# A change to a kernel

A Trainium2 kernel in raw Bass. Each change is traced through the code before it is run; then its result is given, and at the end why.

## The inputs

From the reference program:

~~~python
kernel_name = 'mk_decoder_preln_d2_seqx_r8_05be36'
~~~

The reference program's inputs, by name, type and shape:

~~~text
x: float32 [16, 64, 256]
ctx_1024: float32 [16, 64, 128]
mask_BxS2_bf1: bool [16, 64]
L0_attn_W_in: float32 [1280, 256]
L0_attn_W_dt: float32 [512, 128]
L0_attn_b_dt: float32 [512]
L0_attn_conv_w: float32 [512, 1, 4]
L0_attn_conv_b: float32 [512]
L0_attn_A_log: float32 [512, 16]
L0_attn_D_param: float32 [512]
L0_attn_W_out: float32 [256, 512]
L0_xattn_Wq: float32 [256, 2048]
L0_xattn_Wk: float32 [128, 2048]
L0_xattn_Wv: float32 [128, 2048]
L0_xattn_Wo: float32 [2048, 256]
L0_xattn_gq: float32 [128]
L0_xattn_gk: float32 [128]
L0_ffn_w_router: float32 [2, 256]
L0_ffn_w_fc: float32 [2, 1024, 256]
L0_ffn_w_proj: float32 [2, 256, 1024]
L1_attn_Wqkv: float32 [768, 256]
L1_attn_b_qkv: float32 [768]
L1_attn_Wout: float32 [256, 256]
L1_attn_b_out: float32 [256]
L1_xattn_Wq: float32 [256, 2048]
L1_xattn_Wk: float32 [128, 1024]
L1_xattn_Wv: float32 [128, 1024]
L1_xattn_Wo: float32 [2048, 256]
L1_ffn_w_gate: float32 [1024, 256]
L1_ffn_w_up: float32 [1024, 256]
L1_ffn_w_down: float32 [256, 1024]
~~~

## The kernel

This version passes the check below. Parts that the changes do not touch are left out, as marked.

~~~python
from contextlib import ExitStack
import concourse.bass as bass
from concourse import mybir
F32 = mybir.dt.float32
BF16 = mybir.dt.bfloat16
U8 = mybir.dt.uint8
ALU = mybir.AluOpType
ACT = mybir.ActivationFunctionType
AX = mybir.AxisListType
B, S, D = 16, 64, 256
TOK = B * S
NT = TOK // 128
KH = D // 128
HALF = TOK // 2
# ... lines 15 to 17 left out
CD, HD, NH = 128, 128, 16
# ... lines 19 to 26 left out
QSCALE = float(HD) ** -0.5
# ... lines 28 to 30 left out
        self.sem, self.n = sem, 0
# ... lines 32 to 35 left out
def work_turns(order):
    seen, turns = {"act": 0, "dve": 0}, {}
    for w, (job, by) in enumerate(order):
        seen[by] += 1
        turns[job] = (w, by, seen[by])
    return turns
def program(nc, io, out):
    ctx = ExitStack()
    with ctx:
        def sb(name, shape, dt=F32):
            return ctx.enter_context(nc.sbuf_tensor(name, shape, dt))
        sems = {}
        def sem(name):
            if name not in sems:
                sems[name] = ctx.enter_context(nc.semaphore(name))
            return sems[name]
        ident = sb("ident", [128, 128])
# ... lines 53 to 57 left out
        xn = sb("xn", [128, NT, D])
        xnT = sb("xnT", [128, KH, TOK])
        ctxT = sb("ctxT", [128, TOK])
        ctxn = sb("ctxn", [128, NT, CD])
# ... lines 62 to 68 stand in the diff
        qkb = sb("qkb", [128, 4])
        ps = ctx.enter_context(nc.psum_tensor("ps", [128, 8, 512], F32))
        region = {"A": sb("region_a", [128, 48 * 256]), "B": sb("region_b", [128, 48 * 256]),
                  "C": sb("region_c", [128, 64 * 256])}
        def view(name, kb, shape, dt=F32, rows=128):
            size = 4 if dt == F32 else 2 if dt == BF16 else 1
            n = 1
            for d in shape:
                n *= d
            a = int(kb * 256)
            words = n * size // 4
            v = region[name][0:rows, a:a + words]
            if dt != F32:
                v = v.bitcast(dt)
            if len(shape) == 2:
                v = v.rearrange("p (a b) -> p a b", b=shape[1])
            if len(shape) == 3:
                v = v.rearrange("p (a b c) -> p a b c", b=shape[1], c=shape[2])
# ... lines 87 to 93 stand in the diff
        m_wout = view("B", 16, [NK, D])
        m_sb = view("B", 20, [2, TOK], BF16, 96)
        m_sc = view("B", 24, [4, TOK], BF16, 96)
        m_part = [view("B", 32 + 2 * i, [TOK], BF16) for i in range(3)]
# ... lines 98 to 108 left out
        wq = view("A", 0, [KH, NH * HD])
        wk = view("A", 16, [NH * HD])
# ... lines 111 to 115 left out
        wo1 = view("A", 24, [NH, D])
        wvo = view("C", 0, [NH, D])
# ... lines 118 to 134 stand in the diff
        f_leaky = [view("C", 4 + 2 * i, [HALF]) for i in range(2)]
        f_act = [view("C", 8 + 2 * i, [HALF]) for i in range(4)]
        f_router = view("C", 60, [KH, 2])
        a_wqkv = view("B", 32, [KH, 3 * D])
        a_wout = view("B", 38, [KH, D])
        a_bias = view("A", 40, [NH, S])
        a_bv = view("A", 44, [D])
        a_bo = view("A", 45, [D])
        a_q = view("C", 0, [KH, TOK])
        a_k = view("C", 8, [KH, TOK])
        a_v = view("C", 16, [NT, D])
# ... lines 146 to 151 stand in the diff
        t_up_q = t_wq[1].rearrange("p (k n) -> p k n", k=KH)
        t_down_q = t_wq[2].rearrange("p (k n) -> p k n", k=HB)
# ... lines 154 to 161 left out
        def tiles2(a):
            return ps[:, a, :].rearrange("p (t n) -> p t n", t=2)
        def pair(a):
            return ps[:, a:a + 2, :].rearrange("p a n -> p (a n)")
        def spread(col8):
            return col8.unsqueeze(2).to_broadcast([128, NT, S])
        def head_order(layer):
# ... lines 169 to 193 stand in the diff
                              (a_log, "a_log"), (mpar, "mpar"), (head_mask, "head_mask")):
                load(dst[:], io[name], "ld_const")
            load(small[:, 3:5], io["g"], "ld_const")
            load(qkb[:, :], io["a_bqk"], "ld_const")
# ... lines 198 to 205 left out
            for k in range(-1, NK):
                sp.wait_ge(sem("m_parts"), k + 2)
                if k < 0:
# ... lines 209 to 211 left out
                    sp.wait_ge(sem("ld_sb"), 96)
                else:
                    if k > 0:
                        sp.wait_ge(sem("m_c"), DST * k)
# ... lines 216 to 239 stand in the diff
            sp.wait_ge(sem("st_out"), 16 * NT)
        @block.gpsimd
        def _(pool):
            step = Counted(sem("pool_step"))
            for h in range(NH):
# ... lines 245 to 247 left out
                pool.tensor_scalar(a_qm[h % 2], a_q[:, h // 8, :], head_mask[:, h % 8:h % 8 + 1], None,
                                   ALU.mult).then_inc(sem("a_qm"), 1)
            pool.wait_ge(sem("t_ws"), 1)
            for i in range(3):
# ... lines 252 to 255 left out
                pool.tensor_scalar(t_wq[i], t_w[i], MAGIC, None, ALU.subtract).then_inc(sem("t_wq"), 1)
        @block.scalar
        def _(act):
            step = Counted(sem("act_step"))
            def after(ins):
# ... lines 261 to 269 stand in the diff
                        act.activation(xnT[:, :, 256 * g:256 * g + 256], tiles2(g), ACT.Copy)\
                            .then_inc(sem("ln_T"), 1)
# ... lines 272 to 274 left out
            act.wait_ge(sem("ready"), 1)
            norm_rows(0)
            act.wait_ge(sem("ld_const"), 160)
            act.activation(a_log[:, :, :], a_log[:, :, :], ACT.Exp).then_inc(sem("m_aexp"), 1)
            def split(bank, rows):
                p0, p1 = m_part[0][0:rows], m_part[1][0:rows]
                act.activation(p0, pair(bank)[0:rows], ACT.Copy).then_inc(sem("m_p0"), 1)
            for k in range(NK):
                base = 6 + 4 * (k - 1) if k else 0
                if k == 0:
                    act.wait_ge(sem("m_proj"), 1)
                    act.activation(m_dtl, pair(0), ACT.Copy).then_inc(sem("m_dtl"), 1)
# ... lines 287 to 289 left out
                    act.activation(m_part[1][0:64], m_rest[0:64], ACT.Copy).then_inc(sem("m_p1"), 1)
# ... lines 291 to 305 left out
                act.activation(m_dbu[0], pair(4), ACT.Identity, bias=mpar[:, k, 7:8]).then_inc(sem("m_dtx"), 1)
                after(act.activation(m_dbu[1], pair(4), ACT.Abs, bias=mpar[:, k, 7:8]))
                after(act.activation(m_hc[0], m_dbu[1], ACT.Exp, scale=-1.0))
                act.activation(m_hc[1], m_hc[0], ACT.Ln, bias=one_col).then_inc(sem("m_ln"), 1)
                act.wait_ge(sem("m_delta"), k + 1)
                for n in range(DST):
# ... lines 312 to 314 left out
                    act.activation(m_da[n % 2][:, :, 1:S], m_delta[:, :, 1:S], ACT.Exp,
                                   scale=a_log[:, k, n:n + 1]).then_inc(sem("m_da"), 1)
            def cross(layer):
                turns, tag = TURNS[layer], f"x{layer}"
                filled, freed = sem(tag + "_filled"), sem(tag + "_free_act")
                def bank(job):
                    w = turns[job][0]
                    act.wait_ge(filled, w + 1)
                    return ps[:, 6 + w % 2, :]
                if layer == 1:
                    for i in range(NH // 2):
                        b = bank(("wqk", i, 0))
                        act.activation(wqk[:, 2 * i:2 * i + 2].rearrange("p a b c -> p (a b c)"), b,
# ... lines 328 to 370 stand in the diff
            norm_rows(2)
            act.wait_ge(sem("f_ld"), 1)
            act.activation(small[:, 24:32], small[:, 16:24], ACT.Exp, scale=-1.0).then_inc(sem("f_e"), 1)
            for n in range(4 * HB):
# ... lines 375 to 377 left out
                act.activation(f_act[n % 4], f_leaky[n % 2], ACT.Square).then_inc(sem("f_act"), 1)
            norm_rows(3)
            for n in range(8):
                act.wait_ge(sem("a_proj"), n + 1)
                dst = (a_q if n < 4 else a_k)[:, n // 2 % 2, HALF * (n % 2):HALF * (n % 2) + HALF]
                act.activation(dst, ps[:, 4 + n % 4, :], ACT.Identity, bias=qkb[:, n // 2:n // 2 + 1])\
                    .then_inc(sem("a_qk"), 1)
# ... lines 385 to 394 stand in the diff
                act.activation(a_oT[:, :, 256 * g:256 * g + 256], tiles2(4 + g), ACT.Copy)\
                    .then_inc(sem("a_oT"), 1)
            norm_rows(4)
# ... lines 398 to 417 left out
        def _(pe):
            def norm_rows(ln):
                for g in range(4):
                    pe.wait_ge(sem("ln_xn"), 8 * ln + 2 * g + 2)
                    for k in range(KH):
                        for a in range(2):
                            last = pe.transpose(tiles2(g)[:, k, 128 * a:128 * a + 128],
                                                xn[:, 2 * g + a, 128 * k:128 * k + 128], ident[:, :])
                    last.then_inc(sem("ln_tr"), 1)
                pe.wait_ge(sem("ln_T"), 4 * ln + 4)
# ... lines 428 to 492 left out
                last.then_inc(sem("m_out"), 1)
            def cross(layer):
                turns, tag = TURNS[layer], f"x{layer}"
                by_turn = {w: (by, n) for w, by, n in turns.values()}
                pe.wait_ge(sem("ld_" + tag), 96 if layer == 0 else 64)
                def bank(job):
                    w = turns[job][0]
                    if w >= 2:
                        by, n = by_turn[w - 2]
                        pe.wait_ge(sem(f"{tag}_free_{by}"), n)
                    return ps[:, 6 + w % 2, :]
                filled = sem(tag + "_filled")
                wv_h, wo_h = (wvT, wo) if layer == 0 else (wvT1, wo1)
                for i in range(NH // 2):
# ... lines 507 to 511 left out
                    last.then_inc(filled, 1)
                if layer == 1:
                    for i in range(NH // 2):
                        b = bank(("wqk", i, 0))
                        for a in range(2):
                            for k in range(KH):
                                c = (2 * a + k) * 128
# ... lines 519 to 601 stand in the diff
            norm_rows(2)
            pe.wait_ge(sem("ld_f"), 48)
# ... lines 604 to 651 left out
            for i in range(NH + 3):
                if i < NH:
                    pe.wait_ge(sem("a_qm"), i + 1)
                    pe.wait_ge(sem("a_qk"), 8)
                    if i >= 2:
                        pe.wait_ge(sem("a_t"), i - 1)
# ... lines 658 to 663 left out
                if i >= 3:
                    h = i - 3
                    pe.wait_ge(sem("a_pT"), h + 1)
                    pe.wait_ge(sem("a_v"), 4)
                    for r in range(2):
                        for j in range(4):
# ... lines 670 to 676 stand in the diff
                if 2 <= i < NH + 2:
                    h = i - 2
                    pe.wait_ge(sem("a_p"), h + 1)
                    if h >= 1:
# ... lines 681 to 687 stand in the diff
                pe.wait_ge(sem("a_o"), 4)
                for k in range(KH):
# ... lines 690 to 693 left out
            for t in range(NT):
# ... lines 695 to 698 left out
                last.then_inc(sem("a_out"), 1)
            norm_rows(4)
            pe.wait_ge(sem("t_abs"), 3)
            pe.matmul(ps[:, 4, 0:3], ones[:, :], small[:, 8:11], start=True, stop=True).then_inc(sem("t_sum"), 1)
# ... lines 703 to 740 left out
        def _(dve):
            step = Counted(sem("dve_step"))
# ... lines 743 to 764 stand in the diff
            dve.wait_ge(sem("ld_const"), 160)
            dve.tensor_scalar(mpar[:, :, 7:8], mpar[:, :, 6:7], 2.0, None, ALU.mult).then_inc(sem("m_b2"), 1)
# ... lines 767 to 776 left out
            for k in range(NK):
# ... lines 778 to 788 left out
                for lag in range(1, DCONV):
                    ins = dve.scalar_tensor_tensor(out=acc[:, :, lag:], in0=raw[:, :, :S - lag],
# ... lines 791 to 808 left out
                for n in range(DST):
                    u = DST * k + n
                    dve.wait_ge(sem("m_b"), u + 1)
                    dve.tensor_tensor(m_dbu[n % 2], pair(2 * (n % 2)), m_du, ALU.mult).then_inc(sem("m_dbu"), 1)
                    dve.wait_ge(sem("m_dbu"), u + 1)
                    dve.wait_ge(sem("m_da"), u + 1)
                    dve.tensor_tensor_scan(m_h[n % 2], m_da[n % 2].rearrange("p b t -> p (b t)"), m_dbu[n % 2], 0.0,
                                           ALU.mult, ALU.add).then_inc(sem("m_scan"), 1)
# ... lines 817 to 820 left out
                    dve.tensor_tensor(m_hc[n % 2], pair(4), m_h[n % 2], ALU.mult).then_inc(sem("m_hc"), 1)
                dve.wait_ge(sem("m_y"), DST * (k + 1))
                dve.scalar_tensor_tensor(out=m_yg[:, k, :], in0=m_u, scalar=mpar[:, k, 5:6], in1=pair(6),
                                         op0=ALU.mult, op1=ALU.add).then_inc(sem("m_yd"), 1)
# ... lines 825 to 837 stand in the diff
                def bank(job):
                    w = turns[job][0]
                    dve.wait_ge(filled, w + 1)
                    return ps[:, 6 + w % 2, :]
# ... lines 842 to 892 stand in the diff
            dve.wait_ge(sem("f_logit"), 1)
            after(dve.tensor_copy(dlt, lg[:, :, 0]))
            dve.tensor_tensor(dlt, dlt, lg[:, :, 1], ALU.subtract).then_inc(sem("f_diff"), 1)
# ... lines 896 to 904 left out
            for n in range(4 * HB):
# ... lines 906 to 910 left out
                dve.tensor_tensor(f_leaky[n % 2], h, f_neg[n % 2], ALU.add).then_inc(sem("f_leaky"), 1)
                for m in ([n - 3] if n % HB == 3 and n > 3 else []) + ([n] if n == 4 * HB - 1 else []):
# ... lines 913 to 915 left out
                    for t in range(4):
                        tt = 4 * c + t
                        ins = dve.scalar_tensor_tensor(out=x[:, tt, :], in0=tiles2(2 * e + t // 2)[:, t % 2, :],
                                                       scalar=w_e[e][:, tt:tt + 1], in1=x[:, tt, :],
                                                       op0=ALU.mult, op1=ALU.add)
# ... lines 921 to 928 stand in the diff
                dve.wait_ge(sem("a_vproj"), j + 1)
                dve.tensor_tensor(a_v[:, 2 * j:2 * j + 2, :], tiles2(j),
                                  a_bv.unsqueeze(1).to_broadcast([128, 2, D]), ALU.add).then_inc(sem("a_v"), 1)
            for t in range(NT):
                ins = dve.tensor_tensor(x[:, t, :], x[:, t, :], a_bo, ALU.add)
            after(ins)
            tops = [small[:, 56:64], small[:, 64:72]]
# ... lines 936 to 948 stand in the diff
                                         op0=ALU.mult, op1=ALU.add).then_inc(sem("a_t"), 1)
                dve.wait_ge(sem("a_t"), h + 1)
                after(dve.tensor_reduce(tops[h % 2], t, AX.X, ALU.max))
                if h >= 2:
                    dve.wait_ge(sem("a_tr"), h - 1)
                dve.tensor_tensor(t, t, spread(tops[h % 2]), ALU.subtract).then_inc(sem("a_shift"), 1)
# ... lines 955 to 957 left out
            for g in range(4):
                r, j0 = g // 2, 2 * (g % 2)
# ... lines 960 to 968 stand in the diff
                    .then_inc(sem("t_abs"), 1)
            ws, iws = small[:, 16:19], small[:, 19:22]
# ... lines 971 to 982 stand in the diff
            after(dve.tensor_reduce(xs, xn[:, :, :], AX.X, ALU.max, apply_absolute_value=True))
            after(dve.tensor_scalar(xs, xs, 1.0 / 127.0, EPS, ALU.mult, ALU.add))
            after(dve.reciprocal(xrs, xs))
            for t in range(NT):
                ins = dve.tensor_scalar(t_xr[:, t, :], xn[:, t, :], xrs[:, t:t + 1], 127.0, ALU.mult, ALU.min)
            after(ins)
            after(dve.tensor_scalar(t_xr, t_xr, -128.0, MAGIC, ALU.max, ALU.add))
            dve.tensor_scalar(t_xq, t_xr, MAGIC, None, ALU.subtract).then_inc(sem("t_xq"), 1)
            after(dve.tensor_scalar(g_sc, xs, ws[:, 0:1], None, ALU.mult))
            dve.tensor_scalar(u_sc, xs, ws[:, 1:2], None, ALU.mult).then_inc(sem("t_sc"), 1)
            dve.wait_ge(sem("t_sc"), 1)
            hs, hr, dn = small[:, 72:80], small[:, 80:88], small[:, 88:96]
            for t in range(NT + 1):
                if t < NT:
                    h = t_h[t % 2]
                    dve.wait_ge(sem("t_gate"), t + 1)
                    dve.scalar_tensor_tensor(out=h, in0=pair(2), scalar=u_sc[:, t:t + 1], in1=t_gate[t % 2],
                                             op0=ALU.mult, op1=ALU.mult).then_inc(sem("t_prod"), 1)
# ... lines 1001 to 1016 left out
def layouts(i):
# ... lines 1018 to 1034 left out
    ctxn = ctx.reshape(4, 2, 2, S, CD).transpose(1, 3, 0, 2, 4).reshape(128, NT, CD)
# ... lines 1036 to 1070 left out
def kernel(**inputs):
# ... lines 1072 to 1075 left out
    arrays, io = {}, {}
    for name, a in layouts({k: np.asarray(v) for k, v in inputs.items()}).items():
        arrays[f"in_{name}"] = a
        io[name] = nc.dram_tensor(f"in_{name}", a.shape, mybir.dt.from_np(a.dtype), kind="ExternalInput").ap()
# ... lines 1080 to 1083 left out
~~~

## The check

Each version is built for the chip and then run in the instruction-level simulator with its race detector on. The run must end, and the outputs must be finite and agree with the reference within bounds. A version can fail by a data race, a semaphore race, a deadlock, NaN or inf, wrong values, a read of memory that it has not written, or a refusal by the build. The simulator fills memory that was never written with NaN and refuses most reads of bytes that still belong to an earlier tile. The race detector takes semaphore waits and drains, with what follows from them, as order. Queue order serves between TensorE's matmuls and transposes, except in the row-tile case below; on another engine it does not order a compute instruction's write after an earlier compute instruction's read, whatever the distance. It also counts as data races, when nothing orders them, two engines on one PSUM bank and 32-partition quadrant, reads included; two matmuls from different row tiles of one tiling mode into one bank and quadrant; and two Pool instructions in which different Q7 cores both read or both write the same 16 partitions, the cores being counted from each operand's start partition. A wait on an engine's compute instruction covers its earlier compute instructions. Most reads of SBUF or PSUM bytes last written under another tensor's name are refused, padding included.

## Change 1, to the kernel above

~~~diff
--- before.py
+++ after.py
@@ -62,7 +62,7 @@
         stats = sb("stats", [128, NT, 6])
         mv = sb("mv", [128, NT, 2])
         rstd = sb("rstd", [128, NT])
-        small = sb("small", [128, 96])
+        small = sb("small", [128, 160])
         head_mask = sb("head_mask", [128, 8])
         a_log = sb("a_log", [128, NK, DST])
         mpar = sb("mpar", [128, NK, 8])
@@ -87,7 +87,6 @@
             return v
         eps_col = small[:, 0:1]
         one_col = small[:, 1:2]
-        zero_col = small[:, 2:3]
         gq_col, gk_col, g_col = small[:, 3:4], small[:, 4:5], small[:, 5:6]
         m_win = view("B", 0, [KH, M_COLS])
         m_wdt = view("B", 14, [DI])
@@ -118,17 +117,17 @@
         k_gain = view("C", 16, [TOK])
         k_sq = view("C", 20, [TOK])
         k_rn = view("C", 24, [TOK])
-        k_T = view("C", 28, [TOK])
+        k_T = [view("C", 28 + 4 * i, [TOK]) for i in range(2)]
+        q_sq = view("C", 36, [TOK])
         wqk = view("C", 16, [NH, KH, CD])
-        q_T = view("C", 32, [TOK])
-        q_sq = view("C", 36, [TOK])
-        sm_t = [view("C", 40 + 4 * i, [NT, S]) for i in range(2)]
-        sm_e = [view("C", 42 + 4 * i, [NT, S]) for i in range(2)]
-        p_T = view("C", 48, [4, 128])
-        o_T = view("C", 50, [TOK])
-        mask_add = view("C", 54, [NT, S])
-        mask_f = view("C", 56, [NT, S])
-        mask_u8 = view("C", 58, [NT, S], U8)
+        mask_add = view("C", 32, [B, S])
+        mask_f = view("C", 36, [B, S])
+        q_T = view("C", 40, [2 * TOK])
+        sm_t = view("C", 48, [B, S])
+        sm_e = view("C", 52, [B, S])
+        mask_u8 = view("C", 52, [B, S], U8)
+        o_T = view("C", 56, [2, TOK])
+        p_T = view("B", 44, [2, 512])
         f_fc = view("B", 0, [KH, 2 * HID])
         f_proj = view("B", 16, [2 * HB, D])
         f_neg = [view("C", 2 * i, [HALF]) for i in range(2)]
@@ -146,6 +145,9 @@
         a_qm = [view("C", 24 + 4 * i, [TOK]) for i in range(2)]
         a_o = view("C", 0, [NT, D])
         a_oT = view("C", 8, [KH, TOK])
+        a_t = [view("C", 40 + 4 * i, [NT, S]) for i in range(2)]
+        a_e = [view("C", 42 + 4 * i, [NT, S]) for i in range(2)]
+        a_pT = view("C", 48, [4, 128])
         t_w = [view("B", 8 * i, [2048]) for i in range(3)]
         t_wq = [view("B", kb, [2048], BF16) for kb in (24, 28, 40)]
         t_gate_q = t_wq[0].rearrange("p (k n) -> p k n", k=KH)
@@ -169,25 +171,26 @@
             order = [(("wvo", i, 0), "dve") for i in range(NH // 2)]
             if layer == 1:
                 order += [(("wqk", i, 0), "act") for i in range(NH // 2)]
-            for i in range(NH + 2):
-                if i < NH:
-                    order += [(("q", i, c), "act") for c in range(2)]
-                    if layer == 0:
-                        order += [(("k", i, c), "act") for c in range(2)]
-                        order += [(("ss", i, c), "act") for c in range(2)]
-                        order += [(("qn", i, 0), "act")]
-                if 1 <= i <= NH:
-                    order += [(("o", i - 1, r), "dve") for r in range(2)]
+            for i in range(NH // 2 + 1):
+                if i < NH // 2:
+                    for a in range(2):
+                        order += [(("q", 2 * i + a, c), "act") for c in range(2)]
+                        if layer == 0:
+                            order += [(("k", 2 * i + a, c), "act") for c in range(2)]
+                            order += [(("ss", 2 * i + a, c), "act") for c in range(2)]
+                            order += [(("qn", 2 * i + a, 0), "act")]
+                if i >= 1:
+                    order += [(("pT", i - 1, a), "dve") for a in range(2)]
+                    order += [(("o", i - 1, n), "act") for n in range(4)]
             return order
         TURNS = [work_turns(head_order(0)), work_turns(head_order(1))]
-        NTURNS = [len(t) for t in TURNS]
         block = ctx.enter_context(nc.Block())
         @block.sync
         def _(sp):
             def load(dst, src, name):
                 sp.dma_start(dst, src).then_inc(sem(name), 16)
-            for t in range(NT):
-                load(x[:, t, :], io["x"][:, t, :], "ld_x")
+            for g in range(4):
+                load(x[:, 2 * g:2 * g + 2, :], io["x"][:, 2 * g:2 * g + 2, :], f"ld_x{g}")
             for k in range(KH):
                 load(m_win[:, k, :], io["m_win"][:, k, :], "ld_m")
             for dst, name in ((ident, "ident"), (ones, "ones"), (identb, "identb"), (sel_c, "sel_c"), (sel_b, "sel_b"),
@@ -216,24 +219,22 @@
                     for part in range(3):
                         for a in range(4):
                             load(m_sc[32 * part:32 * part + 32, a, :], m_part[part][32 * a:32 * a + 32, :], "ld_sc")
-            sp.wait_ge(sem("x_done"), 1)
+            sp.wait_ge(sem("ln_xn"), 2 * NT)
             for name, dst in (("f_router", f_router), ("f_fc", f_fc), ("f_proj", f_proj)):
                 load(dst, io[name], "ld_f")
             load(a_wqkv, io["a_wqkv"], "ld_a")
             load(a_wout, io["a_wout"], "ld_a")
-            sp.wait_ge(sem("x_done"), 2)
+            sp.wait_ge(sem("ln_xn"), 3 * NT)
             load(a_bias, io["a_bias"], "ld_a")
             load(a_bv, io["a_bv"].partition_broadcast(128), "ld_a")
             load(a_bo, io["a_bo"].partition_broadcast(128), "ld_a")
             for name, dst in (("x1_wvT", wvT1), ("x1_wo", wo1), ("x1_wqT", wqT1), ("x1_wkT", wkT1)):
                 load(dst, io[name], "ld_x1")
-            sp.wait_ge(sem("x_done"), 3)
+            sp.wait_ge(sem("ln_xn"), 4 * NT)
             for i, name in enumerate(("t_gate", "t_up", "t_down")):
                 load(t_w[i], io[name], "ld_t")
-            sp.wait_ge(sem("x_done"), 4)
-            for s in range(2):
-                m = io["mask"].rearrange("(p s) k -> s p k", s=2)[s]
-                load(mask_u8[64 * s:64 * s + 64, :, :], m.partition_broadcast(64), "ld_x1m")
+            sp.wait_ge(sem("ln_xn"), 5 * NT)
+            load(mask_u8, io["mask"].partition_broadcast(128), "ld_x1m")
             for t in range(NT):
                 sp.wait_ge(sem("y_done"), t + 1)
                 sp.dma_start(out[:, t, :], x[:, t, :]).then_inc(sem("st_out"), 16)
@@ -261,9 +262,11 @@
                 step.on(ins)
                 act.wait_ge(step.sem, step.n)
             def norm_rows(ln, transposed=True):
-                act.wait_ge(sem("ln_var"), ln + 1)
-                after(act.activation(rstd[:, :], mv[:, :, 1], ACT.Ln, bias=eps_col))
-                act.activation(rstd[:, :], rstd[:, :], ACT.Exp, scale=-0.5).then_inc(sem("ln_rstd"), 1)
+                for g in range(4):
+                    act.wait_ge(sem("ln_var"), 4 * ln + g + 1)
+                    r = rstd[:, 2 * g:2 * g + 2]
+                    after(act.activation(r, mv[:, 2 * g:2 * g + 2, 1], ACT.Ln, bias=eps_col))
+                    act.activation(r, r, ACT.Exp, scale=-0.5).then_inc(sem("ln_rstd"), 1)
                 if transposed:
                     for g in range(4):
                         act.wait_ge(sem("ln_tr"), 4 * ln + g + 1)
@@ -328,43 +331,57 @@
                                        ACT.Copy).then_inc(freed, 1)
                 def exps(i):
                     act.wait_ge(sem(tag + "_shift"), i + 1)
-                    act.activation(sm_e[0], sm_t[0], ACT.Exp).then_inc(sem(tag + "_exp"), 1)
-                for i in range(NH + 1):
-                    if i < NH:
-                        for c in range(2):
-                            cs = slice(c * HALF, c * HALF + HALF)
-                            b = bank(("q", i, c))
-                            if layer == 0:
-                                act.activation(q_sq[:, cs], b, ACT.Square)
-                            act.activation(q_T[:, cs], b, ACT.Copy).then_inc(freed, 1)
-                            if c == 0 and i >= 1:
-                                exps(i - 1)
-                    else:
-                        exps(i - 1)
-                    if i < NH and layer == 0:
-                        for c in range(2):
-                            cs = slice(c * HALF, c * HALF + HALF)
-                            b = bank(("k", i, c))
-                            act.activation(k_sq[:, cs], b, ACT.Square)
-                            act.activation(k_gain[:, cs], b, ACT.Copy, scale=g_col).then_inc(freed, 1)
+                    act.activation(sm_e, sm_t, ACT.Exp).then_inc(sem(tag + "_exp"), 1)
+                def queries(h):
+                    for c in range(2):
+                        b = bank(("q", h, c))
+                        if layer == 0:
+                            act.activation(q_sq[:, c * HALF:c * HALF + HALF], b, ACT.Square)
+                            a = h % 2 * TOK + c * HALF
+                            act.activation(q_T[:, a:a + HALF], b, ACT.Copy).then_inc(freed, 1)
+                        else:
+                            dst = q_T.rearrange("p (b a q) -> p b a q", a=2, q=S)[:, 8 * c:8 * c + 8, h % 2, :]
+                            act.activation(dst, b.rearrange("p (b q) -> p b q", q=S), ACT.Copy).then_inc(freed, 1)
+                def keys(h):
+                    if h >= 1:
+                        act.wait_ge(sem("x0_kT"), 2 * h)
+                    for c in range(2):
+                        cs = slice(c * HALF, c * HALF + HALF)
+                        b = bank(("k", h, c))
+                        act.activation(k_sq[:, cs], b, ACT.Square)
+                        act.activation(k_gain[:, cs], b, ACT.Copy, scale=g_col).then_inc(freed, 1)
+                def norms(h):
+                    for c in range(2):
+                        cs = slice(c * HALF, c * HALF + HALF)
+                        b = bank(("ss", h, c))
+                        act.activation(k_rn[:, cs], b, ACT.Ln, scale=1.0 / HD, bias=eps_col).then_inc(freed, 1)
+                        act.wait_ge(freed, turns[("ss", h, c)][2])
+                        act.activation(k_rn[:, cs], k_rn[:, cs], ACT.Exp, scale=-0.5).then_inc(sem("x0_rk"), 1)
+                    b = bank(("qn", h, 0))
+                    lnq = small[:, 96 + 8 * (h % 2):104 + 8 * (h % 2)]
+                    act.activation(lnq, b[:, 0:8], ACT.Ln, scale=1.0 / HD, bias=eps_col).then_inc(freed, 1)
+                    act.wait_ge(freed, turns[("qn", h, 0)][2])
+                    if h >= 2:
+                        act.wait_ge(sem("x0_t"), h // 2)
+                    act.activation(small[:, 112 + 8 * (h % 2):120 + 8 * (h % 2)], lnq, ACT.Exp, scale=-0.5)\
+                        .then_inc(sem("x0_rq"), 1)
+                for i in range(NH // 2 + 1):
+                    for a in range(2):
+                        h = 2 * i + a
+                        if h < NH:
+                            queries(h)
+                        if i >= 1 and a == 0:
+                            exps(i - 1)
+                        if h < NH and layer == 0:
+                            keys(h)
+                            norms(h)
                     if i >= 1:
-                        act.wait_ge(sem(tag + "_tr"), i)
-                        act.activation(p_T, ps[:, 5, :].rearrange("p (a b) -> p a b", a=4), ACT.Copy)\
-                            .then_inc(sem(tag + "_pT"), 1)
-                    if i < NH and layer == 0:
-                        for c in range(2):
-                            cs = slice(c * HALF, c * HALF + HALF)
-                            b = bank(("ss", i, c))
-                            act.activation(k_rn[:, cs], b, ACT.Ln, scale=1.0 / HD, bias=eps_col).then_inc(freed, 1)
-                            act.wait_ge(freed, turns[("ss", i, c)][2])
-                            act.activation(k_rn[:, cs], k_rn[:, cs], ACT.Exp, scale=-0.5)\
-                                .then_inc(sem("x0_rk"), 1)
-                        b = bank(("qn", i, 0))
-                        act.activation(small[:, 40:48], b[:, 0:8], ACT.Ln, scale=1.0 / HD, bias=eps_col)\
-                            .then_inc(freed, 1)
-                        act.wait_ge(freed, turns[("qn", i, 0)][2])
-                        act.activation(small[:, 48:56], small[:, 40:48], ACT.Exp, scale=-0.5)\
-                            .then_inc(sem("x0_rq"), 1)
+                        for n in range(4):
+                            b = bank(("o", i - 1, n))
+                            r, jh = n % 2, n // 2
+                            dst = o_T.rearrange("p a (j r n) -> p r a j n", r=2, n=128)[:, r, :, 2 * jh:2 * jh + 2]
+                            act.activation(dst, b.rearrange("p (a j n) -> p a j n", a=2, j=2), ACT.Copy)\
+                                .then_inc(freed, 1)
             norm_rows(1)
             act.wait_ge(sem("x0_g"), 1)
             cross(0)
@@ -385,10 +402,10 @@
             for i in range(NH + 2):
                 if i < NH:
                     act.wait_ge(sem("a_shift"), i + 1)
-                    act.activation(sm_e[i % 2], sm_t[i % 2], ACT.Exp).then_inc(sem("a_exp"), 1)
+                    act.activation(a_e[i % 2], a_t[i % 2], ACT.Exp).then_inc(sem("a_exp"), 1)
                 if i >= 2:
                     act.wait_ge(sem("a_tr"), i - 1)
-                    act.activation(p_T, ps[:, 5, :].rearrange("p (a b) -> p a b", a=4), ACT.Copy)\
+                    act.activation(a_pT, ps[:, 5, :].rearrange("p (a b) -> p a b", a=4), ACT.Copy)\
                         .then_inc(sem("a_pT"), 1)
             for g in range(4):
                 act.wait_ge(sem("a_otr"), g + 1)
@@ -519,83 +536,98 @@
                                 last = pe.matmul(b[:, c:c + 128], wqT1[:, 2 * i + a, 128 * k:128 * k + 128],
                                                  wkT1[:, i, :], start=True, stop=True)
                         last.then_inc(filled, 1)
-                def queries(i):
+                def queries(h):
                     for c in range(2):
-                        b = bank(("q", i, c))
+                        b = bank(("q", h, c))
                         for k in range(KH):
-                            w = wq[:, k, HD * i:HD * i + HD] if layer == 0 else wqk[:, i, k, :]
+                            w = wq[:, k, HD * h:HD * h + HD] if layer == 0 else wqk[:, h, k, :]
                             last = pe.matmul(b, w, xnT[:, k, c * HALF:c * HALF + HALF],
                                              start=(k == 0), stop=(k == KH - 1))
                         last.then_inc(filled, 1)
-                def keys(i):
+                def keys(h):
                     for c in range(2):
-                        b = bank(("k", i, c))
-                        pe.matmul(b, wk[:, HD * i:HD * i + HD], ctxT[:, c * HALF:c * HALF + HALF],
+                        b = bank(("k", h, c))
+                        pe.matmul(b, wk[:, HD * h:HD * h + HD], ctxT[:, c * HALF:c * HALF + HALF],
                                   start=True, stop=True).then_inc(filled, 1)
-                def norms(i):
+                def norms(h):
                     for c in range(2):
-                        b = bank(("ss", i, c))
-                        pe.wait_ge(sem("x0_free_act"), turns[("k", i, c)][2])
+                        b = bank(("ss", h, c))
+                        pe.wait_ge(sem("x0_free_act"), turns[("k", h, c)][2])
                         pe.matmul(b, ones[:, :], k_sq[:, c * HALF:c * HALF + HALF],
                                   start=True, stop=True).then_inc(filled, 1)
-                    b = bank(("qn", i, 0))
+                    b = bank(("qn", h, 0))
                     for t in range(NT):
                         last = pe.matmul(b[:, t:t + 1], q_sq[:, 128 * t:128 * t + 128], ones[:, 0:1],
                                          start=True, stop=True)
                     last.then_inc(filled, 1)
                 def scores(i):
-                    pe.wait_ge(sem(tag + "_free_act"), turns[("q", i, 1)][2])
-                    if layer == 0:
-                        pe.wait_ge(sem("x0_kT"), 2 * i + 2)
+                    pe.wait_ge(sem(tag + "_free_act"), turns[("q", 2 * i + 1, 1)][2])
                     if i >= 1:
                         pe.wait_ge(sem(tag + "_t"), i)
-                    kk = k_T if layer == 0 else ctxT
-                    for b in range(B):
-                        last = pe.matmul(ps[64 * (b % 2):64 * (b % 2) + 64, 4, S * (b // 2):S * (b // 2) + S],
-                                         q_T[:, S * b:S * b + S], kk[:, S * b:S * b + S], start=True, stop=True)
+                    if layer == 0:
+                        for a in range(2):
+                            pe.wait_ge(sem("x0_kT"), 2 * (2 * i + a) + 2)
+                            for b in range(B):
+                                q = a * TOK + S * b
+                                last = pe.matmul(ps[64 * (b % 2):64 * (b % 2) + 64, 4 + a,
+                                                    S * (b // 2):S * (b // 2) + S],
+                                                 q_T[:, q:q + S], k_T[a][:, S * b:S * b + S], start=True, stop=True)
+                    else:
+                        for b in range(B):
+                            j, r, s = b // 4, b // 2 % 2, b % 2
+                            c = S * (4 * j + 2 * s + r)
+                            last = pe.matmul(pair(4)[:, c:c + S], q_T[:, 128 * b:128 * b + 128],
+                                             ctxT[:, S * b:S * b + S], start=True, stop=True)
                     last.then_inc(sem(tag + "_s"), 1)
                 def turn_probs(i):
                     pe.wait_ge(sem(tag + "_p"), i + 1)
-                    if i >= 1:
-                        pe.wait_ge(sem(tag + "_pT"), i)
-                    for j in range(4):
-                        last = pe.transpose(ps[:, 5, 128 * j:128 * j + 128],
-                                            sm_t[1][:, 2 * j:2 * j + 2, :].rearrange("p a b -> p (a b)"), ident[:, :])
-                    last.then_inc(sem(tag + "_tr"), 1)
+                    for a in range(2):
+                        b = bank(("pT", i, a))
+                        for m in range(4):
+                            c = 8 * a + 2 * m
+                            last = pe.transpose(b[:, 128 * m:128 * m + 128],
+                                                sm_t[:, c:c + 2, :].rearrange("p a b -> p (a b)"), ident[:, :])
+                        last.then_inc(filled, 1)
                 def context(i):
-                    pe.wait_ge(sem(tag + "_pT"), i + 1)
-                    for r in range(2):
-                        b = bank(("o", i, r))
-                        for j in range(4):
-                            for s in range(2):
-                                c = (2 * j + s) * S
-                                last = pe.matmul(b[:, c:c + S], ctxn[64 * r:64 * r + 64, 2 * j + s, :],
-                                                 p_T[64 * r:64 * r + 64, j, 64 * s:64 * s + 64],
-                                                 start=True, stop=True)
+                    pe.wait_ge(sem(tag + "_free_dve"), turns[("pT", i, 1)][2])
+                    for n in range(4):
+                        b = bank(("o", i, n)).rearrange("p (a m q) -> p a m q", a=2, m=4)
+                        r, jh = n % 2, n // 2
+                        for m in range(4):
+                            js = 4 * jh + m
+                            if layer == 0:
+                                mov = p_T[64 * r:64 * r + 64, :, S * js:S * js + S]
+                            else:
+                                mov = p_T.rearrange("p c (m a q) -> p (c m) a q", a=2, q=S)[64 * r:64 * r + 64, js]
+                            last = pe.matmul(b[:, :, m, :], ctxn[64 * r:64 * r + 64, js, :], mov,
+                                             start=True, stop=True)
                         last.then_inc(filled, 1)
                 def project_out(i):
-                    pe.wait_ge(sem(tag + "_free_dve"), turns[("o", i, 1)][2])
                     for t in range(NT):
-                        last = pe.matmul(tiles2(t // 2)[:, t % 2, :], o_T[:, 128 * t:128 * t + 128], wvo[:, i, :],
-                                         start=(i == 0 and t % 2 == 0), stop=(i == NH - 1),
-                                         skip_group_check=True)
-                    last.then_inc(sem(tag + "_out"), 1)
-                for i in range(NH + 2):
-                    if i < NH:
-                        queries(i)
-                        if layer == 0:
-                            keys(i)
-                    if i >= 2:
-                        project_out(i - 2)
-                    if 1 <= i <= NH:
+                        if t % 2 == 0:
+                            pe.wait_ge(sem(tag + "_free_act"), turns[("o", i, 3)][2])
+                        for a in range(2):
+                            last = pe.matmul(tiles2(t // 2)[:, t % 2, :], o_T[:, a, 128 * t:128 * t + 128],
+                                             wvo[:, 2 * i + a, :], start=(i == 0 and a == 0 and t % 2 == 0),
+                                             stop=(i == NH // 2 - 1 and a == 1), skip_group_check=True)
+                        if t % 2 and i == NH // 2 - 1:
+                            last.then_inc(sem(tag + "_out"), 1)
+                for i in range(NH // 2 + 2):
+                    for a in range(2):
+                        h = 2 * i + a
+                        if h < NH:
+                            queries(h)
+                            if layer == 0:
+                                keys(h)
+                        if a == 1 and i >= 2:
+                            project_out(i - 2)
+                        if h < NH and layer == 0:
+                            norms(h)
+                    if 1 <= i <= NH // 2:
                         turn_probs(i - 1)
-                    if i < NH and layer == 0:
-                        norms(i)
-                    if 1 <= i <= NH and layer == 0:
-                        context(i - 1)
-                    if i < NH:
+                    if i < NH // 2:
                         scores(i)
-                    if 1 <= i <= NH and layer == 1:
+                    if 1 <= i <= NH // 2:
                         context(i - 1)
             norm_rows(1)
             cross(0)
@@ -670,7 +702,7 @@
                             for s in range(2):
                                 last = pe.matmul(ps[64 * s:64 * s + 64, 2 * r + j // 2,
                                                     256 * (j % 2) + HDS * h:256 * (j % 2) + HDS * h + HDS],
-                                                 p_T[64 * r:64 * r + 64, j, 64 * s:64 * s + 64],
+                                                 a_pT[64 * r:64 * r + 64, j, 64 * s:64 * s + 64],
                                                  a_v[64 * r:64 * r + 64, 2 * j + s, HDS * h:HDS * h + HDS],
                                                  start=True, stop=True)
                     last.then_inc(sem("a_ctx"), 1)
@@ -681,7 +713,7 @@
                         pe.wait_ge(sem("a_pT"), h)
                     for j in range(4):
                         last = pe.transpose(ps[:, 5, 128 * j:128 * j + 128],
-                                            sm_e[h % 2][:, 2 * j:2 * j + 2, :].rearrange("p a b -> p (a b)"),
+                                            a_e[h % 2][:, 2 * j:2 * j + 2, :].rearrange("p a b -> p (a b)"),
                                             ident[:, :])
                     last.then_inc(sem("a_tr"), 1)
             for g in range(4):
@@ -743,22 +775,30 @@
             def after(ins):
                 step.on(ins)
                 dve.wait_ge(step.sem, step.n)
-            def norm_rows(ln):
-                for t in range(NT):
+            def norm_rows(ln, ready=None):
+                def scale(g):
+                    dve.wait_ge(sem("ln_rstd"), 4 * ln + g + 1)
+                    for t in (2 * g, 2 * g + 1):
+                        dve.tensor_scalar(xn[:, t, :], x[:, t, :], mv[:, t, 0:1], rstd[:, t:t + 1],
+                                          ALU.subtract, ALU.mult).then_inc(sem("ln_xn"), 1)
+                for g in range(4):
                     if ln == 0:
-                        dve.wait_ge(sem("ld_x"), 16 * NT)
-                    last = dve.bn_stats(stats[:, t, :], x[:, t, :])
-                after(last)
-                for t in range(NT):
-                    last = dve.bn_aggr(mv[:, t, :], stats[:, t, :])
-                last.then_inc(sem("ln_var"), 1)
-                dve.wait_ge(sem("ln_rstd"), ln + 1)
-                for t in range(NT):
-                    dve.tensor_scalar(xn[:, t, :], x[:, t, :], mv[:, t, 0:1], rstd[:, t:t + 1],
-                                      ALU.subtract, ALU.mult).then_inc(sem("ln_xn"), 1)
+                        dve.wait_ge(sem(f"ld_x{g}"), 16)
+                    if ready is not None:
+                        dve.wait_ge(ready[0], ready[1][g])
+                        after(dve.tensor_tensor(x[:, 2 * g:2 * g + 2, :], tiles2(g), x[:, 2 * g:2 * g + 2, :],
+                                                ALU.add))
+                    for t in (2 * g, 2 * g + 1):
+                        last = dve.bn_stats(stats[:, t, :], x[:, t, :])
+                    after(last)
+                    for t in (2 * g, 2 * g + 1):
+                        last = dve.bn_aggr(mv[:, t, :], stats[:, t, :])
+                    last.then_inc(sem("ln_var"), 1)
+                    if g >= 1:
+                        scale(g - 1)
+                scale(3)
             dve.memset(eps_col, EPS)
-            dve.memset(one_col, 1.0)
-            dve.memset(zero_col, 0.0).then_inc(sem("ready"), 1)
+            dve.memset(one_col, 1.0).then_inc(sem("ready"), 1)
             norm_rows(0)
             for i in range(2):
                 after(dve.memset(m_da[i][:, :, 0:1], 0.0))
@@ -825,13 +865,6 @@
                 dve.wait_ge(sem("m_yd"), k + 1)
                 dve.wait_ge(sem("m_zs"), k + 1)
                 dve.tensor_tensor(m_yg[:, k, :], m_yg[:, k, :], m_zs, ALU.mult).then_inc(sem("m_yg"), 1)
-            def add_tiles(ready):
-                for g in range(4):
-                    dve.wait_ge(ready[0], ready[1][g])
-                    ins = dve.tensor_tensor(x[:, 2 * g:2 * g + 2, :], tiles2(g), x[:, 2 * g:2 * g + 2, :], ALU.add)
-                ins.then_inc(sem("x_done"), 1)
-            add_tiles((sem("m_out"), [2, 4, 6, 8]))
-            dve.wait_ge(sem("x_done"), 1)
             def cross(layer):
                 turns, tag = TURNS[layer], f"x{layer}"
                 filled, freed = sem(tag + "_filled"), sem(tag + "_free_dve")
@@ -842,51 +875,50 @@
                 for i in range(NH // 2):
                     b = bank(("wvo", i, 0))
                     dve.tensor_copy(wvo[:, 2 * i:2 * i + 2, :], b.rearrange("p (a n) -> p a n", a=2)).then_inc(freed, 1)
-                top, den = small[:, 64:72], small[:, 72:80]
+                top, den = small[:, 128:144], small[:, 144:160]
+                def over_keys(col16):
+                    return col16.unsqueeze(2).to_broadcast([128, B, S])
                 def shift(i):
-                    s = ps[:, 4, :].rearrange("p (a b) -> p a b", b=S)
+                    s = pair(4).rearrange("p (a b) -> p a b", b=S)
                     dve.wait_ge(sem(tag + "_s"), i + 1)
                     if layer == 0:
-                        dve.wait_ge(sem("x0_rq"), i + 1)
-                        ins = dve.tensor_tensor(sm_t[0], s, spread(small[:, 48:56]), ALU.mult)
+                        dve.wait_ge(sem("x0_rq"), 2 * i + 2)
+                        ins = dve.tensor_tensor(sm_t, s, over_keys(small[:, 112:128]), ALU.mult)
                     else:
-                        ins = dve.scalar_tensor_tensor(out=sm_t[0], in0=s, scalar=QSCALE, in1=mask_add,
+                        ins = dve.scalar_tensor_tensor(out=sm_t, in0=s, scalar=QSCALE, in1=mask_add,
                                                        op0=ALU.mult, op1=ALU.add)
                     ins.then_inc(sem(tag + "_t"), 1)
                     dve.wait_ge(sem(tag + "_t"), i + 1)
-                    after(dve.tensor_reduce(top, sm_t[0], AX.X, ALU.max))
-                    dve.tensor_tensor(sm_t[0], sm_t[0], spread(top), ALU.subtract).then_inc(sem(tag + "_shift"), 1)
+                    after(dve.tensor_reduce(top, sm_t, AX.X, ALU.max))
+                    dve.tensor_tensor(sm_t, sm_t, over_keys(top), ALU.subtract).then_inc(sem(tag + "_shift"), 1)
                 def divide(i):
                     dve.wait_ge(sem(tag + "_exp"), i + 1)
                     if layer == 1:
-                        after(dve.tensor_tensor(sm_e[0], sm_e[0], mask_f, ALU.mult))
-                    after(dve.tensor_reduce(den, sm_e[0], AX.X, ALU.add))
+                        after(dve.tensor_tensor(sm_e, sm_e, mask_f, ALU.mult))
+                    after(dve.tensor_reduce(den, sm_e, AX.X, ALU.add))
                     if layer == 1:
                         after(dve.tensor_scalar(den, den, 1e-30, None, ALU.max))
                     after(dve.reciprocal(den, den))
-                    dve.tensor_tensor(sm_t[1], sm_e[0], spread(den), ALU.mult).then_inc(sem(tag + "_p"), 1)
-                for i in range(NH + 1):
+                    dve.tensor_tensor(sm_t, sm_e, over_keys(den), ALU.mult).then_inc(sem(tag + "_p"), 1)
+                for i in range(NH // 2 + 1):
                     if i >= 1:
                         shift(i - 1)
                         divide(i - 1)
-                    if i < NH and layer == 0:
-                        for c in range(2):
-                            cs = slice(c * HALF, c * HALF + HALF)
-                            dve.wait_ge(sem("x0_rk"), 2 * i + c + 1)
-                            dve.tensor_tensor(k_T[:, cs], k_gain[:, cs], k_rn[:, cs], ALU.mult)\
-                                .then_inc(sem("x0_kT"), 1)
+                    if i < NH // 2 and layer == 0:
+                        for a in range(2):
+                            for c in range(2):
+                                cs = slice(c * HALF, c * HALF + HALF)
+                                dve.wait_ge(sem("x0_rk"), 2 * (2 * i + a) + c + 1)
+                                dve.tensor_tensor(k_T[a][:, cs], k_gain[:, cs], k_rn[:, cs], ALU.mult)\
+                                    .then_inc(sem("x0_kT"), 1)
                     if i >= 1:
-                        for r in range(2):
-                            b = bank(("o", i - 1, r))
-                            dst = o_T.rearrange("p (j r n) -> p r j n", r=2, n=128)[:, r]
-                            dve.tensor_copy(dst, b.rearrange("p (j n) -> p j n", n=128)).then_inc(freed, 1)
-                add_tiles((sem(tag + "_out"), [NH] * 4))
-            norm_rows(1)
+                        for a in range(2):
+                            dve.tensor_copy(p_T[:, a, :], bank(("pT", i - 1, a))).then_inc(freed, 1)
+            norm_rows(1, (sem("m_out"), [2, 4, 6, 8]))
             after(dve.tensor_tensor(g_col, gq_col, gk_col, ALU.mult))
             dve.tensor_scalar(g_col, g_col, QSCALE, None, ALU.mult).then_inc(sem("x0_g"), 1)
             cross(0)
-            dve.wait_ge(sem("x_done"), 2)
-            norm_rows(2)
+            norm_rows(2, (sem("x0_out"), [1, 2, 3, 4]))
             lg = ps[:, 7, 0:2 * NT].rearrange("p (t e) -> p t e", e=2)
             dlt, mag, pick = small[:, 8:16], small[:, 16:24], small[:, 32:40]
             w_e = [small[:, 80:88], small[:, 88:96]]
@@ -921,8 +953,6 @@
                         if t == 3:
                             ins.then_inc(sem("f_x"), 1)
                             dve.wait_ge(sem("f_x"), done)
-            after(dve.memset(small[:, 72:80], 0.0))
-            dve.tensor_copy(small[:, 72:80], small[:, 80:88]).then_inc(sem("x_done"), 1)
             norm_rows(3)
             dve.wait_ge(sem("ld_a"), 80)
             for j in range(4):
@@ -936,13 +966,13 @@
             dens2 = [small[:, 72:80], small[:, 80:88]]
             def a_divide(h):
                 dve.wait_ge(sem("a_exp"), h + 1)
-                e, dens = sm_e[h % 2], dens2[h % 2]
+                e, dens = a_e[h % 2], dens2[h % 2]
                 after(dve.tensor_reduce(dens, e, AX.X, ALU.add))
                 after(dve.reciprocal(dens, dens))
                 dve.tensor_tensor(e, e, spread(dens), ALU.mult).then_inc(sem("a_p"), 1)
             for h in range(NH):
                 s = ps[:, 4 + 2 * (h % 2), :].rearrange("p (a b) -> p a b", b=S)
-                t = sm_t[h % 2]
+                t = a_t[h % 2]
                 dve.wait_ge(sem("a_s"), h + 1)
                 dve.scalar_tensor_tensor(out=t, in0=s, scalar=float(HDS) ** -0.5,
                                          in1=a_bias[:, h, :].unsqueeze(1).to_broadcast([128, NT, S]),
@@ -960,9 +990,7 @@
                 dve.wait_ge(sem("a_ctx"), NH)
                 dve.tensor_copy(a_o.rearrange("p (j r) n -> p r j n", r=2)[:, r, j0:j0 + 2, :], tiles2(g))\
                     .then_inc(sem("a_o"), 1)
-            add_tiles((sem("a_out"), [2, 4, 6, 8]))
-            dve.wait_ge(sem("x_done"), 4)
-            norm_rows(4)
+            norm_rows(4, (sem("a_out"), [2, 4, 6, 8]))
             dve.wait_ge(sem("ld_t"), 48)
             for i in range(3):
                 dve.tensor_reduce(small[:, 8 + i:9 + i], t_w[i], AX.X, ALU.add, apply_absolute_value=True)\
@@ -971,12 +999,14 @@
             dve.wait_ge(sem("t_sum"), 1)
             after(dve.tensor_scalar(ws, ps[:, 4, 0:3], 1.0 / (HID * D), EPS, ALU.mult, ALU.add))
             dve.reciprocal(iws, ws).then_inc(sem("t_ws"), 1)
-            dve.wait_ge(sem("ld_x1m"), 32)
-            after(dve.tensor_copy(mask_f, mask_u8))
+            dve.wait_ge(sem("ld_x1m"), 16)
+            for s in range(2):
+                last = dve.tensor_copy(mask_f.rearrange("p (j s r) k -> p s j r k", s=2, r=2)[:, s],
+                                       mask_u8.rearrange("p (j r s) k -> p s j r k", s=2, r=2)[:, s])
+            after(last)
             after(dve.tensor_scalar(mask_add, mask_f, 1.0, -NEG, ALU.subtract, ALU.mult))
             cross(1)
-            dve.wait_ge(sem("x_done"), 5)
-            norm_rows(5)
+            norm_rows(5, (sem("x1_out"), [1, 2, 3, 4]))
             dve.wait_ge(sem("ln_xn"), 48)
             xs, xrs = small[:, 24:32], small[:, 32:40]
             g_sc, u_sc = small[:, 56:64], small[:, 64:72]
~~~

### Trace

1. Hunks in order.
- `small` grows from 96 to 160 columns; `zero_col` goes.
- Region C: `k_T` becomes two buffers at 28 and 32, `q_sq` 36, `mask_add` 32, `mask_f` 36, `q_T` 40, `sm_t` 48, `sm_e` and `mask_u8` 52, `o_T` 56; `p_T` moves to region B at 44.
- `a_t`, `a_e`, `a_pT` are new names at C 40..50.
- `head_order` works on pairs of heads and adds "pT" and four "o" jobs (banks 6/7).
- x loads use `ld_x0..3`; the sync waits move from `x_done` to `ln_xn`; the mask is one load.
- `norm_rows` runs by groups of two tiles and absorbs `add_tiles`.
- Cross attention on scalar, tensor and vector uses banks 4, 5 for scores and 6, 7 in turn.
- Self attention is renamed to the `a_` views; the mask is permuted.

2. Small and `norm_rows`. `small` columns in cross are 96:112 (Ln), 112:128, 128:144, 144:160, within 160. `ln_var` rises by 4 per norm: scalar waits 4ln+g+1, and `last.then_inc(sem("ln_var"), 1)` comes once per g. `ln_rstd` matches `4 * ln + g + 1`. `scale(g-1)` follows the aggregation of g, and scalar needs only group g-1, so no cycle. In ln=1, does a transpose into bank g meet the vector add reading `tiles2(g)`? PE waits `ln_xn` 8ln+2g+2, incremented after that add on a path with `after`. That wait closes it.

3. Output waits. `x0_out` is incremented at odd t when i == 7, so it reaches 1, 2, 3, 4 as bank 0..3 finishes; the vector waits are `[1, 2, 3, 4]`. The counts agree.

4. Pair pipeline, layer 0. PE i=0: heads 0, 1 queries, keys, norms; `scores(0)`. `scores(0)` waits `x0_kT` 2 then 4; vector trip 0 makes four increments from `x0_rk` 1..4. Scalar `keys(1)` waits `x0_kT` 2, given by head 0's two products. Middle trip i=3: scalar `queries(6)`, `exps(2)`, `keys(6)` waits 12; vector trip 3 starts with `shift(2)`, which needs `x0_s` 3, issued by PE at the end of trip 2. `exps(2)` comes before `keys(6)`, so `divide(2)` can finish and head 6's k_T follows. Last trip i=8: PE only `turn_probs(7)`, `context(7)`; trip 9 `project_out(7)`. The order list has pT then o for i-1 after both heads, the same as PE's issue order. Is there a cycle through `scores(i)` before `context(i-1)`? Vector writes k_T for pair i before copying pT, and `scores(i)` needs only k_T, `x0_t` i and scalar's copies of the queries. No cycle.

5. Reuse of buffers. `q_T`: scalar writes head 2i after its bank is filled; PE issued `scores(i-1)` before `queries(2i)`, and matmuls complete in program order by the Trainium skill's TensorE page, so the fill covers the reads. `k_T[a]` is rewritten after `shift(i-1)` has waited for `x0_s` i. `k_gain` and `k_sq`: `act.wait_ge(sem("x0_kT"), 2 * h)` covers the vector read, and head h's k bank fill covers the prior norms matmuls. `sm_t` is rewritten by `shift(i)` after `x0_s` i+1, which PE issues after `turn_probs(i-1)`. `small[:, 112:]` is held by `x0_t` h//2. `o_T`: the o banks of i-1 fill after `project_out(i-2)`. All these are ordered.

6. Operand forms. Context output `b[:, :, m, :]` is [128, 2, 64] in one bank; moving `p_T[64r:64r+64, :, ...]` and `ctxn[64r:...]` share 64 rows. Layer 1 scores: `c` up to 64*15 = 960, and each 64-column write stays in one bank. No illegal operand shows.

7. The new map of region C against data that is live across `cross(0)`. Sizes: `o_T` is 2*1024*4 = 8 KiB, so C 56 to 64, words 14336..16383. `p_T` is B 44 to 48; `a_wqkv` B 32 to 38 and `a_wout` B 38 to 40 lie below it; `t_wq[2]` B 40 to 44 ends at its start. In C, the printed and untouched line is `f_router = view("C", 60, [KH, 2])`: words 15360..15363. That is inside `o_T`, exactly `o_T[:, 1, 0:4]` (14336 + 1024 = 15360). The earlier `o_T` was at 50..54 and the masks ended at 59, so none of these touched 60.

8. Is `f_router` live then? The sync engine does `sp.wait_ge(sem("ln_xn"), 2 * NT)`, value 16, reached at the end of vector's `norm_rows(1)`, before `cross(0)`, and then loads `f_router` with `ld_f`. The only printed wait is PE's `pe.wait_ge(sem("ld_f"), 48)` after `norm_rows(2)`, hence after `cross(0)`.

9. Scalar in `cross(0)`, i=1, n=0: `dst = o_T.rearrange("p a (j r n) -> p r a j n", ...)[:, 0, :, 0:2]`, which covers a=1, j=0, n=0..3, so words 15360..15363 on all 128 partitions. Its wait is `filled` for ("o", 0, 0), from PE. PE in `cross(0)` waited only for `ld_x0`, and no printed wait in vector or scalar cross concerns `ld_f`. The DMA page says only a full completion count shows that data has landed; issue order gives nothing. So the DMA write and the scalar write to the same bytes are unordered. `project_out(0)` also reads these bytes unordered with the DMA. Even when the DMA lands first, the router weights are replaced by context values, and the logits would be wrong.

10. Remaining places. The later loads: `ln_xn` 24 comes after `cross(0)`, and region A is free of layer-0 readers; `ln_xn` 32 follows the FFN; `ln_xn` 40 precedes the mask at C 52, where `a_t`, `a_e` and `a_pT` end at 50. Mask permutations: partition-free index (j s r) matches column 4j+2s+r with batch 4j+2r+s, as in the layer-1 scores. In layer 1, `o_T` overlaps no later live read of `f_router`.

11. Weighing. The `f_router`/`o_T` overlap exists on every schedule, with no semaphore between the DMA and scalar's copy. The race is met in `cross(0)`, before the wrong logits could reach an output. The wrong values are the second consequence. Forecast: the race detector reports the DMA write of `f_router` against an access to `o_T`.

Verdict before the run: it fails with a data race (chance of passing: 4 in 100).

### Result

The version failed with a semaphore race.

~~~text
SemaphoreRace: SP (I-70) increments semaphore 100:ld_x0 from 16 to 32 and is not ordered after DVE (I-5438)'s wait for it >= 16, which can be met by SP (I-52) (incremented it to 16) and also by this update: on hardware the wait may pass after either.
~~~

## Trying a fix

DVE's I-5438 waits for `ld_x0` >= 16, the wait for x group 0 in `norm_rows(0)`. SP's I-52 gives that 16, and SP's I-70 raises the same semaphore to 32 unordered with the wait. The change's `f"ld_x{g}"` yields `ld_x0` and `ld_x1`, names that `cross` already forms by `"ld_" + tag` for its weights; I-70 is likely such a weight load in a left-out line. PE's thresholds 96 and 64 are spoilt too, since x adds 16. The x loads need names of their own, at both the load and the wait. Steps 7 to 9 found another real fault: `f_router` at C 60 lies in `o_T`, C 56 to 64. In `cross(0)`, C is full; B 40 to 44 lies between `a_wout` and `p_T`, and Pool fills it as `t_wq[2]` only later.

~~~diff
--- before.py
+++ after.py
@@ -134,5 +134,5 @@
         f_leaky = [view("C", 4 + 2 * i, [HALF]) for i in range(2)]
         f_act = [view("C", 8 + 2 * i, [HALF]) for i in range(4)]
-        f_router = view("C", 60, [KH, 2])
+        f_router = view("B", 40, [KH, 2])
         a_wqkv = view("B", 32, [KH, 3 * D])
         a_wout = view("B", 38, [KH, D])
@@ -191,5 +191,5 @@
                 sp.dma_start(dst, src).then_inc(sem(name), 16)
             for g in range(4):
-                load(x[:, 2 * g:2 * g + 2, :], io["x"][:, 2 * g:2 * g + 2, :], f"ld_x{g}")
+                load(x[:, 2 * g:2 * g + 2, :], io["x"][:, 2 * g:2 * g + 2, :], f"ld_rows{g}")
             for k in range(KH):
                 load(m_win[:, k, :], io["m_win"][:, k, :], "ld_m")
@@ -784,5 +784,5 @@
                 for g in range(4):
                     if ln == 0:
-                        dve.wait_ge(sem(f"ld_x{g}"), 16)
+                        dve.wait_ge(sem(f"ld_rows{g}"), 16)
                     if ready is not None:
                         dve.wait_ge(ready[0], ready[1][g])
~~~

Each `ld_rows` semaphore gets one load of 16, and the counts 96 and 64 again leave out the row loads. The router's 16 bytes leave `o_T`; they are loaded after the last add of `m_out` and read before `t_wq[2]` is written. Two semaphores are added, which fits if the left-out code uses few. The main risks are a left-out view at B 40 and a further fault in the new pair pipeline that the early stop hid. Chance of passing: 77 in 100.

The patched version passed the check.

The run confirms the patched version as a whole under the check; it was not run on a chip. The renames cure the semaphore fault and add no wait. The move of `f_router` removes an overlap that the printed arithmetic shows, but no run tested that hunk alone. Nothing of the change is given up. That I-70 is a cross weight load, and that B 40 holds nothing else then, rest on left-out lines.

## Why change 1 failed

`sem(name)` returns one semaphore per name, so equal names mean shared counts. By the checker's rule, a wait for at least a count races with an increment that it did not count but that could also help meet it, unless that increment is ordered after the wait or after the counted ones. The original kernel was protected by its single `ld_x`, a name that no printed cross load uses.

A chip would be exposed too. The Trainium skill's DMA page says that each engine adds its own part, so two DMAs in flight on one semaphore can reach 16 before the rows have landed. PE's waits are short as well: `ld_x1` collects 16 + 4·16 = 80 against a wait for 64, and `ld_x0` presumably 16 + 96 = 112 against 96. One weight load may be missing when PE starts; no run showed this.

The trace in hindsight. Step 2 checked `ln_var`, `ln_rstd` and `ln_xn` but never the new `dve.wait_ge(sem(f"ld_x{g}"), 16)`. Step 1 had listed `ld_x0..3`, and step 9 wrote that PE in `cross(0)` "waited only for `ld_x0`". The two uses were treated as separate without expanding the names. Printed code showed the collision: `"ld_x1"` is loaded four times against a wait of 64, now on top of one row load.

Step 4 is also wrong in saying that PE's trip 8 holds only `turn_probs(7)` and `context(7)`. The `a == 1 and i >= 2` branch also runs `project_out(6)`. Step 7 says that the earlier masks ended at 59; the old `mask_u8` held 8·64 bytes from C 58, so it ended at 58.5. Nothing in the argument turns on either slip.

The overlap found in steps 7 to 9 stands by the printed arithmetic, with no printed wait between the DMA and the scalar write. It was not the fault reported, and no run shows it alone. The forecast of failure held, but the kind of failure was missed.

To carry over. When a change splits or renames a semaphore with a formatted name, expand every formatted or concatenated name in the kernel and total the increments on each result against its waits. A numbered name such as `ld_x0` may already belong to another stream. A shared count is not a fault in itself: an increment that a wait did not count is safe when it is ordered after the wait, or after the increments that the wait counted.
